# A change to a kernel

A Trainium2 kernel in raw Bass. Each change is traced through the code before it is run; then its result is given, and at the end why.

## The inputs

From the reference program:

~~~python
kernel_name = 'mk_adaln_d2_jaxref_r8_9ad184'
~~~

The reference program's inputs, by name, type and shape:

~~~text
L0_attn_x: float32 [8, 512, 128]
L0_ffn_shared_w1: float32 [512, 128]
L0_ffn_shared_b1: float32 [512]
L0_ffn_shared_w2: float32 [128, 512]
L0_ffn_shared_b2: float32 [128]
L0_ffn_router_w: float32 [8, 128]
L0_ffn_router_b: float32 [8]
L0_ffn_spec_w1: float32 [8, 512, 128]
L0_ffn_spec_b1: float32 [8, 512]
L0_ffn_spec_w2: float32 [8, 128, 512]
L0_ffn_spec_b2: float32 [8, 128]
L0_c: float32 [8, 128]
L0_wmod: float32 [128, 768]
L1_attn_W_qkv: float32 [16, 128, 24]
L1_attn_W_out: float32 [16, 8, 128]
L1_ffn_wf: float32 [128, 128]
L1_ffn_uf: float32 [128, 128]
L1_ffn_bf: float32 [128]
L1_ffn_wi: float32 [128, 128]
L1_ffn_ui: float32 [128, 128]
L1_ffn_bi: float32 [128]
L1_ffn_wc: float32 [128, 128]
L1_ffn_uc: float32 [128, 128]
L1_ffn_bc: float32 [128]
L1_ffn_wo: float32 [128, 128]
L1_ffn_uo: float32 [128, 128]
L1_ffn_bo: float32 [128]
L1_ffn_in_c: float32 [128]
L1_c: float32 [8, 128]
L1_wmod: float32 [128, 768]
~~~

## The kernel

This version passes the check below. Parts that the changes do not touch are left out, as marked.

~~~python
from contextlib import ExitStack
import numpy as np
import concourse.bass as bass
from concourse import mybir
F32 = mybir.dt.float32
F32R = mybir.dt.float32r
BF16 = mybir.dt.bfloat16
ALU = mybir.AluOpType
ACT = mybir.ActivationFunctionType
AX_X = mybir.AxisListType.X
P = 128
NB = 8
S = 512
D = 128
NT = S // P
NE = 9
NR = NE - 1
FF = 512
NC = FF // P
NU = NE * NC
VCH = (3,)
LAG = 3
RING = 6
NH = 16
HD = D // NH
LN_EPS = 1e-5
SIM_EPS = 1e-8
TINY = 1e-37
BIG = 1e30
NPART = 3
KROWS = NPART * NPART * HD
KMAX = KROWS + NPART
VW = 32
FG = 4
MAX_UNITS = [(0, (0, 1, 2, 3)), (1, (0, 1)), (1, (2, 3))] + [(t, (n,)) for t in (2, 3) for n in range(4)]
NM = NH // 4 * len(MAX_UNITS)
UNITS = [u for n in (0, 2) for u in (((n, 0, 0),), ((n, 1, 0), (n, 3, 3 * P)), ((n + 1, 0, 0),),
                                     ((n + 1, 1, 0), (n + 1, 3, 3 * P)), ((n, 2, 0), (n + 1, 2, 2 * P)))]
# ... lines 39 to 46 stand in the diff
A_TH, A_HT, A_COMB, A_RBC, A_EXP, A_OT = 5, 7, 10, 13, 19, 25
P_RSTD1, P_NORM, P_RSTD2 = 1, 8, 28
Y_AT = 8
def wait_low(eng, s, b, i):
    e, c = divmod(i, NC)
    mine = [j for j in range(NC) if (j in VCH) == (c in VCH)]
    eng.wait_ge(s["glv" if c in VCH else "gl"], NE * len(mine) * b + len(mine) * e + mine.index(c) + 1)
class Chain:
    def __init__(self, eng, sem, per, start=0):
        self.eng, self.sem, self.per, self.start = eng, sem, per, start
        self.base, self.n = start, 0
    def batch(self, b):
        assert self.n in (0, self.per), (self.n, self.per)
        self.base, self.n = self.start + b * self.per, 0
    def did(self, ins):
        ins.then_inc(self.sem, 1)
        self.n += 1
    def wait(self):
        self.eng.wait_ge(self.sem, self.base + self.n)
def layer0(nc, ins, X, modT, dram, out, stop):
    modrow_d, comb_d = dram("modrow_d", [NB, 4 * D]), dram("comb_d", [NR, S])
    with ExitStack() as ctx:
        def sb(name, shape, dt=F32):
            return ctx.enter_context(nc.sbuf_tensor(name, shape, dt))
        def sem(name):
            return ctx.enter_context(nc.semaphore("a_" + name))
# ... lines 73 to 97 left out
        th, w1st, w2nd = sb("th", [P, NT]), sb("w1st", [P, NT]), sb("w2nd", [P, NT])
# ... lines 99 to 104 left out
        PS = ctx.enter_context(nc.psum_tensor("PS", [P, 8, 512], F32))
        AUX = PS[:, 0, :]
        def dots_bank(j):
            return PS[:, 1 + j % 2, :]
        def g_bank(i):
            return PS[:, 3 + i % 3, :]
        def y_bank(e):
            return PS[:, 6 + e % 2, :]
        names = ("early weights modrow bc half tanhc silu modps modsb staged0 staged1 whi wlo x_in"
                 " dve_a dve_m pool_a stat rstd ntok htok hT_ps hT n2 rn diag rbc_ps rbc R dots sim E oT_ps oT"
                 " o_ps x1 n2tok h2_ps h2T split mm1 logit_ps top th comb combT_ps combT combd wb1 wb2"
# ... lines 116 to 123 left out
        def _(sp):
# ... lines 125 to 143 left out
            def share_weights(b):
# ... lines 145 to 147 left out
                if isinstance(b, int) and b == 0:
# ... lines 149 to 166 left out
        def _(pool):
# ... lines 168 to 208 left out
            def pair(b, after=True):
                for i in range(NU):
                    low_part(b, i)
                    if after:
# ... lines 213 to 226 left out
        def _(act):
            act.wait_ge(s["early"], EARLY)
            act.activation(silu[:, :, :], cT[:, :, :], ACT.Tanh, scale=0.5).then_inc(s["tanhc"], 1)
            def copy_hT(b):
                act.wait_ge(s["hT_ps"], b + 1)
                act.copy(hT[:, :], AUX).then_inc(s["hT"], 1)
# ... lines 233 to 235 left out
            def copy_norms(b):
                act.wait_ge(s["rbc_ps"], b + 1)
                act.copy(rbc[:, :], AUX).then_inc(s["rbc"], 1)
# ... lines 239 to 242 left out
            def copy_oT(b):
                act.wait_ge(s["oT_ps"], b + 1)
                act.copy(oT[:, :], AUX).then_inc(s["oT"], 1)
            def router_tanh(b):
                act.wait_ge(s["top"], b + 1)
                act.activation(th[:, :], dm[:, :], ACT.Tanh, scale=0.5).then_inc(s["th"], 1)
            def copy_combT(b):
                act.wait_ge(s["combT_ps"], b + 1)
                act.copy(combT[:, :], PS[0:NR, 1, :]).then_inc(s["combT"], 1)
            def gelu(b, i):
                e, c = divmod(i, NC)
                act.wait_ge(s["mm1"], NU * b + i + 1)
                if not (isinstance(b, int) and b == 0 and i < RING):
# ... lines 256 to 258 left out
            for e in range(NE):
                act.wait_ge(s[f"staged{e % 2}"], 32 * (e // 2) + 32)
                act.copy(w1h[:, e, :], stage[:, e % 2, 0, :]).then_inc(s["whi"], 1)
                act.copy(w2h[:, e, :, :].rearrange("p c d -> p (c d)"), stage[:, e % 2, 1, :]).then_inc(s["whi"], 1)
# ... lines 263 to 270 left out
            def pair(b, after=True):
                for i in range(NU):
# ... lines 273 to 277 left out
                    if after:
# ... lines 279 to 291 left out
        def _(pe):
            pe.wait_ge(s["early"], EARLY)
            pe.wait_ge(s["silu"], 1)
            for bank, k0, k1 in ((1, 0, 4), (2, 4, 6)):
                pe.matmul(PS[0:NB, bank, 0:(k1 - k0) * D], silu[:, 0, :],
                          wmod[:, 0, k0:k1, :].rearrange("p k d -> p (k d)"), start=True, stop=True)
            for l in range(2):
                for k in range(6):
                    i = pe.matmul(PS[:, 3, (l * 6 + k) * NB:(l * 6 + k + 1) * NB], wmod[:, l, k, :], silu[:, l, :],
                                  start=True, stop=True)
            i.then_inc(s["modps"], 1)
            def transposes(src, ready, bank=0):
                for t in range(NT):
                    i = pe.transpose(PS[:, bank, t * P:(t + 1) * P], src[:, t, :], ident[:, :])
# ... lines 306 to 309 left out
            def dots(b, j):
# ... lines 311 to 313 left out
                if j == 0 and not (isinstance(b, int) and b == 0):
                    pe.wait_ge(s["combT"], b)
                pe.matmul(dots_bank(j), hT[:, j * P:(j + 1) * P], hT[:, :], start=True, stop=True).then_inc(s["dots"], 1)
            def share_norms(b):
                pe.wait_ge(s["diag"], b + 1)
                pe.wait_ge(s["hT"], b + 1)
                for t in range(NT):
                    i = pe.matmul(PS[:, 0, t * P:(t + 1) * P], ones[:, :], diag[:, t, :], start=True, stop=True)
                i.then_inc(s["rbc_ps"], 1)
            def attend(b, j):
                pe.wait_ge(s["E"], NT * b + j + 1)
                i = pe.matmul(AUX, h_tok[:, j, :], R[:, j, :], start=(j == 0), stop=(j == NT - 1))
# ... lines 326 to 333 left out
            def router(b):
                pe.wait_ge(s["h2T"], b + 1)
                for t in range(NT):
                    i = pe.matmul(PS[:, 1, t * NR:(t + 1) * NR], h2T[:, t * P:(t + 1) * P], rw[:, :],
                                  start=True, stop=True)
                i.then_inc(s["logit_ps"], 1)
            def transpose_comb(b):
                pe.wait_ge(s["comb"], b + 1)
                for t in range(NT):
                    i = pe.transpose(PS[0:NR, 1, t * P:(t + 1) * P], comb[:, t, :], ident[:, :])
# ... lines 344 to 347 left out
            def first_product(b, i):
# ... lines 349 to 351 left out
                if isinstance(b, int) and b == 0 and c == 0:
                    pe.wait_ge(s["wlo"], e + 1)
                if not (isinstance(b, int) and b == 0 and i < 3):
# ... lines 355 to 359 left out
            def second_product(b, i):
                e, c = divmod(i, NC)
                wait_low(pe, s, b, i)
                if c == 0 and not (isinstance(b, int) and b == 0 and e < 2):
# ... lines 364 to 378 left out
            def pair(b, before=True, after=True):
                for i in range(NU):
# ... lines 381 to 387 left out
                    if before and i == T_Z:
                        transpose_z(b - 1)
                    if after:
# ... lines 391 to 394 left out
                        if T_DOTS <= i < T_DOTS + NT:
                            if before and i == T_DOTS + 1:
# ... lines 397 to 408 left out
            pair(0, before=False)
            with pe.Fori(1, NB - 1) as b:
                pair(b)
            pair(NB - 1, after=False)
            transpose_z(NB - 1)
        @block.vector
        def _(dve):
# ... lines 416 to 418 left out
            first.did(dve.scalar_tensor_tensor(out=silu[:, :, :], in0=silu[:, :, :], scalar=1.0, in1=cT[:, :, :],
                                               op0=ALU.add, op1=ALU.mult))
            first.wait()
            dve.tensor_scalar(silu[:, :, :], silu[:, :, :], 0.5, None, ALU.mult).then_inc(s["silu"], 1)
            dve.wait_ge(s["modps"], 1)
            def gate(dst, src, mag):
                first.did(dve.tensor_scalar(dst, src, 0.0, 2.0, ALU.is_ge, ALU.mult))
                first.wait()
                first.did(dve.scalar_tensor_tensor(out=mag, in0=dst, scalar=-1.0, in1=src, op0=ALU.add, op1=ALU.mult))
# ... lines 428 to 430 left out
                return dve.scalar_tensor_tensor(out=dst, in0=dst, scalar=-1.0, in1=mag, op0=ALU.add, op1=ALU.mult)
            ps_row = PS[0:NB, 1:3, :].rearrange("p a (k d) -> p (a k) d", d=D)
            dve.tensor_copy(modrow[:, 0, :], ps_row[:, 0, :])
            dve.tensor_scalar(modrow[:, 1, :], ps_row[:, 1, :], 1.0, None, ALU.add)
            gate(modrow[:, 2, :], ps_row[:, 2, :], rmag[:, 0, :]).then_inc(s["modsb"], 1)
            gate(modrow[:, 3, :], ps_row[:, 5, :], rmag[:, 1, :]).then_inc(s["modsb"], 1)
            ps_T = PS[:, 3, 0:12 * NB].rearrange("p (l k b) -> p l k b", l=2, k=6)
            for k in (0, 3):
                dve.tensor_copy(modT[:, :, k, :], ps_T[:, :, k, :])
                first.did(dve.tensor_scalar(modT[:, :, k + 1, :], ps_T[:, :, k + 1, :], 1.0, None, ALU.add))
                i = gate(modT[:, :, k + 2, :], ps_T[:, :, k + 2, :], gmag[:, :, :])
# ... lines 442 to 449 left out
            def statistics(src):
                for t in range(NT):
                    dve.bn_stats(stats[:, t, :], src[:, t, :])
                dve.drain()
                for t in range(NT):
                    i = dve.bn_aggr(mv[:, t, :], stats[:, t, :])
                i.then_inc(s["stat"], 1)
            def normalize(src, nth, b):
                dve.wait_ge(s["rstd"], 2 * b + nth)
                dve.wait_ge(s["stat"], 2 * b + nth)
                for t in range(NT):
                    i = dve.tensor_scalar(n_tok[:, t, :], src[:, t, :], mv[:, t, 0:1], rstd[:, t:t + 1],
                                          ALU.subtract, ALU.mult)
                return i
            def start_tokens(b):
                ch.batch(b)
                dve.wait_ge(s["x_in"], 16 * b + 16)
                statistics(xs)
            def tokens(b):
                ch.did(normalize(xs, 1, b))
                ch.wait()
                ch.did(dve.tensor_tensor(h_tok[:, :, :], n_tok[:, :, :], rows(1, b), ALU.mult))
                ch.wait()
                dve.tensor_tensor(h_tok[:, :, :], h_tok[:, :, :], rows(0, b), ALU.add).then_inc(s["htok"], 1)
            def norm_diagonals(b):
                dve.wait_ge(s["rn"], b + 1)
                for t in range(NT):
                    i = dve.tensor_scalar(diag[:, t, :], ident[:, :], rn[:, t:t + 1], None, ALU.mult)
                i.then_inc(s["diag"], 1)
            def products_of_norms(b):
                dve.wait_ge(s["rbc"], b + 1)
                for j in range(NT):
                    i = dve.tensor_scalar(R[:, j, :], rbc[:, :], rn[:, j:j + 1], 1.0 / SIM_EPS, ALU.mult, ALU.min)
                i.then_inc(s["R"], 1)
            def similarities(b, j):
                dve.wait_ge(s["dots"], NT * b + j + 1)
                dve.wait_ge(s["R"], b + 1)
                dve.tensor_tensor(R[:, j, :], dots_bank(j), R[:, j, :], ALU.mult).then_inc(s["sim"], 1)
            def attention_out(b):
# ... lines 489 to 492 left out
                for t in range(NT):
                    i = dve.scalar_tensor_tensor(out=n_tok[:, t, :], in0=PS[:, 0, t * P:(t + 1) * P],
                                                 scalar=rsum[:, t:t + 1], in1=h_tok[:, t, :], op0=ALU.mult, op1=ALU.add)
                ch.did(i)
                ch.wait()
                ch.did(dve.tensor_tensor(n_tok[:, :, :], n_tok[:, :, :], rows(2, b), ALU.mult))
# ... lines 499 to 501 left out
                statistics(x1)
                ch.did(dve.tensor_scalar(X[:, b, :, :], x1[:, :, :], 1.0, None, ALU.mult))
            def second_tokens(b):
                normalize(x1, 2, b).then_inc(s["n2tok"], 1)
            def second_modulation(b):
                dve.wait_ge(s["h2_ps"], b + 1)
                dve.tensor_scalar(h2T[:, :], AUX, modT[:, 0, 4, bass.ds(b, 1)], modT[:, 0, 3, bass.ds(b, 1)], ALU.mult,
                                  ALU.add).then_inc(s["h2T"], 1)
            def split_h2(b):
                dve.wait_ge(s["h2T"], b + 1)
                if not (isinstance(b, int) and b == 0):
# ... lines 513 to 520 left out
            def first_largest(sel, src, top):
# ... lines 522 to 526 left out
                mo.did(dve.tensor_tensor(key[:, :, :], key[:, :, :], ranks, ALU.mult))
# ... lines 528 to 531 left out
            def route_first(b):
                mo.batch(b)
                dve.wait_ge(s["logit_ps"], b + 1)
                mo.did(dve.tensor_tensor(L[:, :, :], PS[:, 1, 0:NT * NR].rearrange("p (t e) -> p t e", t=NT),
                                         rb[:, :].unsqueeze(1).broadcast_to([P, NT, NR]), ALU.add))
                first_largest(sel1, L, m1)
            def route_second(b):
                mo.wait()
                mo.did(dve.scalar_tensor_tensor(out=Lb[:, :, :], in0=sel1[:, :, :], scalar=-BIG, in1=L[:, :, :],
                                                op0=ALU.mult, op1=ALU.add))
# ... lines 542 to 544 left out
            def route_weights(b):
                dve.wait_ge(s["th"], b + 1)
                dve.tensor_scalar(w1st[:, :], th[:, :], 0.5, 0.5, ALU.mult, ALU.add)
                mo.did(dve.tensor_scalar(w2nd[:, :], th[:, :], -0.5, 0.5, ALU.mult, ALU.add))
                mo.wait()
                mo.did(dve.tensor_tensor(sel1[:, :, :], sel1[:, :, :], each(w1st), ALU.mult))
                mo.did(dve.tensor_tensor(sel2[:, :, :], sel2[:, :, :], each(w2nd), ALU.mult))
                mo.wait()
                dve.tensor_tensor(comb[:, :, :], sel1[:, :, :], sel2[:, :, :], ALU.add).then_inc(s["comb"], 1)
            def high_part(b, i):
                dve.wait_ge(s["g"], NU * b + i + 1)
                if not (isinstance(b, int) and b == 0 and i < RING):
# ... lines 557 to 562 left out
            def expert_out(b, e):
                dve.wait_ge(s["mm2"], NU * b + NC * (e + 1))
                if e == 0:
                    if not (isinstance(b, int) and b == 0):
# ... lines 567 to 572 left out
                dve.scalar_tensor_tensor(out=tmp[:, e % 2, :], in0=y_bank(e), scalar=b2[:, e:e + 1],
                                         in1=WB[:, e - 1, :], op0=ALU.add, op1=ALU.mult).then_inc(s["y_used"], 1)
            def finish(b):
                dve.wait_ge(s["z_ps"], b + 1)
                dve.tensor_tensor(z_tok[:, :, :], PS[:, 2, :].rearrange("p (t d) -> p t d", t=NT), rows(3, b),
                                  ALU.mult).then_inc(s["z_used"], 1)
# ... lines 579 to 592 left out
            def pair(b, before=True, after=True):
                for i in range(NU):
# ... lines 595 to 601 left out
                    if before and i == V_Z:
                        finish(b - 1)
                    if after:
# ... lines 605 to 624 left out
                if after:
                    split_h2(b + 1)
                expert_out(b, NE - 1)
            pair(0, before=False)
            with dve.Fori(1, NB - 1) as b:
                pair(b)
            pair(NB - 1, after=False)
            finish(NB - 1)
def layer1(nc, ins, out, X, modT, dram, stop):
    q_d, k_d = dram("q_d", [NPART, HD, NH, S], BF16), dram("k_d", [NPART, NPART, HD, NH, S], BF16)
    mx_d, o_d = dram("mx_d", [NPART, NH * S], BF16), dram("o_d", [2, P, S])
    with ExitStack() as ctx:
        def sb(name, shape, dt=F32):
            return ctx.enter_context(nc.sbuf_tensor(name, shape, dt))
        def sem(name):
            return ctx.enter_context(nc.semaphore("b_" + name))
# ... lines 641 to 644 left out
        wsum, yscale = sb("wsum", [P, 1]), sb("yscale", [P, NB])
        gw, gbias, gbh = sb("gw", [P, 8, D]), sb("gbias", [P, 5]), sb("gbh", [P, 2])
        half, eps = sb("halfb", [P, NT]), sb("epsb", [P, NT])
        stat3, mv3, rstd3 = sb("stat3", [P, NT, 6]), sb("mv3", [P, NT, 2]), sb("rstd3", [P, NT])
        n3 = sb("n3", [P, NT, D])
        h3 = sb("h3", [P, S])
        qf, kf, left = sb("qf", [P, S]), sb("kf", [P, S]), sb("left", [P, S])
        q3, k3 = sb("q3", [P, NPART, S], BF16), sb("k3", [P, NPART, S], BF16)
        QST, KST = sb("QST", [KMAX, 2, NH, S], BF16), sb("KST", [KMAX, 2, NH, S], BF16)
        VA = sb("VA", [P, 2, NT, NH, VW])
        nm = sb("nm", [P, 2, NH, NT])
        nmT, nleft = sb("nmT", [NH * NT, P]), sb("nleft", [NH * NT, P])
        nm3 = sb("nm3", [NH * NT, NPART, P], BF16)
        W = sb("W", [P, 2, UG, S])
        OT = sb("OT", [P, 2, S])
        Z, rz, zT = sb("Z", [P, HD + 1, S // HD]), sb("rz", [P, S // HD]), sb("zT", [P, S])
        stat4, mv4, rstd4 = sb("stat4", [P, NT, 6]), sb("mv4", [P, NT, 2]), sb("rstd4", [P, NT])
        n4 = sb("n4", [P, NT, D])
        h4 = sb("h4", [P, S])
        gates, cst = sb("gates", [P, 3, S]), sb("cst", [P, S])
        keep, new = sb("keep", [P, S]), sb("new", [P, S])
        XO, cu = sb("XO", [P, NB, S]), sb("cu", [P, S])
        PS = ctx.enter_context(nc.psum_tensor("PB", [P, 8, S], F32))
        AUX = PS[:, 0, :]
# ... lines 669 to 675 stand in the diff
        loads = [(eye[:, :], ins["ident"]), (wout[:, :], ins["wout"]),
                 (wq[:, :, :], ins["wq"]), (maskf[:, :, :], ins["mask"]), (gw[:, :, :], ins["gw"]),
                 (gbias[:, :], ins["gbias"])]
        LOADS = 16 * len(loads)
        def bodies(eng, body):
            body(0, 0, False, True, True)
            with eng.Fori(0, (NB - 4) // 2) as r:
                for k in range(2):
                    body(2 * r + k + 1, (k + 1) % 2, True, True, True)
            body(NB - 3, (NB - 3) % 2, True, True, True)
            body(NB - 2, (NB - 2) % 2, True, True, False)
            body(NB - 1, (NB - 1) % 2, True, False, False)
        @block.sync
        def _(sp):
            for dst, src in loads:
                sp.dma_start(dst, src).then_inc(s["loads"], 16)
            sp.wait_ge(s["const"], 1)
            for par in range(2):
# ... lines 694 to 699 stand in the diff
                for sq in range(NPART):
                    sp.dma_start(k_d[:, sq].rearrange("s h n q -> (h n) s q"), k3[:, :, :]).then_inc(s["kd"], 16)
            def stack(b, par):
                if not (isinstance(b, int) and b < 2):
                    sp.wait_ge(s["sT"], NV * (b - 1))
                sp.wait_ge(s["qd"], 16 * b + 16)
                for sk in range(NPART):
                    sp.dma_start(QST[sk * NPART * HD:(sk + 1) * NPART * HD, par, :, :].rearrange("p n q -> p (n q)"),
                                 q_d.rearrange("s h n q -> (s h) (n q)")).then_inc(s["qst"], 16)
                sp.wait_ge(s["kd"], 48 * b + 48)
                sp.dma_start(KST[0:KROWS, par, :, :].rearrange("p n q -> p (n q)"),
                             k_d.rearrange("k s h n q -> (k s h) (n q)")).then_inc(s["qst"], 16)
            def share_maxima(b, par):
                sp.wait_ge(s["nm3"], b + 1)
# ... lines 714 to 738 stand in the diff
                for k in range(FG):
                    sp.wait_ge(s["fin"], FG * r + k + 1)
                    sp.dma_start(out[FG * r + k].rearrange("(t p) d -> p t d", p=P),
                                 X[:, FG * r + k, :, :]).then_inc(s["store"], 16)
            sp.wait_ge(s["store"], 16 * NB)
        @block.gpsimd
        def _(pool):
            pool.memset(half[:, :], -0.5)
            pool.memset(eps[:, :], LN_EPS)
            pool.memset(one[:, :], 1.0)
            pool.memset(nm[:, :, :, :], 0.0)
            pool.memset(ones16[:, :], 1.0).then_inc(s["const"], 1)
            pool.memset(VA[:, :, :, :, :], 0.0).then_inc(s["zero"], 1)
            pool.wait_ge(s["zero"], 1)
            for j in range(4):
                c = (j % 3) * (HD + 1) + HD
                i = pool.memset(VA[:, :, :, 4 * j:4 * j + 4, c:c + 1].rearrange("p a k n o -> p (a k) (n o)"), 1.0)
            i.then_inc(s["zero"], 1)
            ch = Chain(pool, s["pool_b"], 1)
            ch4 = Chain(pool, s["dve_p"], 1)
            def inverse_root(ch, dst, src, ready):
                ch.did(pool.tensor_tensor(dst, src, eps[:, :], ALU.add))
                ch.wait()
                pool.tensor_tensor(dst, dst, half[:, :], ALU.pow).then_inc(ready, 1)
            def rstd_third(b):
                ch.batch(b)
                pool.wait_ge(s["st3"], b + 1)
                inverse_root(ch, rstd3[:, :], mv3[:, :, 1], s["rs3"])
            def rstd_fourth(b):
                ch4.batch(b)
                pool.wait_ge(s["st4"], b + 1)
                inverse_root(ch4, rstd4[:, :], mv4[:, :, 1], s["rs4"])
            pool.wait_ge(s["const"], 1)
            rstd_third(0)
            rstd_third(1)
            def body(b, par, before, after, ahead):
                if before:
                    rstd_fourth(b - 1)
                if ahead:
                    rstd_third(b + 2)
            bodies(pool, body)
            rstd_fourth(NB - 1)
        @block.scalar
        def _(act):
            act.wait_ge(s["loads"], LOADS)
            def copy_q(b):
                act.wait_ge(s["q_ps"], b + 1)
                act.activation(qf[:, :], AUX, ACT.Copy, scale=float(HD) ** -0.5).then_inc(s["qf"], 1)
            def copy_k(b):
                act.wait_ge(s["k_ps"], b + 1)
                act.copy(kf[:, :], AUX).then_inc(s["kf"], 1)
            def exps(b, v):
                j = v // UG
                act.wait_ge(s["sT"], NV * b + v + 1)
# ... lines 793 to 798 stand in the diff
                    act.activation(XO[:, b, :], AUX, ACT.Identity, bias=gbias[:, 3:4]).then_inc(s["xo"], 1)
                    return
                act.activation(gates[:, k, :], AUX, ACT.Tanh, bias=gbh[:, k:k + 1] if k < 2 else gbias[:, 2:3],
                               scale=0.5 if k < 2 else 1.0).then_inc(s["gate"], 1)
            for b in range(2):
                copy_q(b)
                copy_k(b)
            def body(b, par, before, after, ahead):
                for v in range(NV):
                    exps(b, v)
                    if before and v in GATES:
                        gate(b - 1, GATES.index(v))
                    if ahead and v == C_Q:
# ... lines 812 to 817 stand in the diff
            act.wait_ge(s["cu_ps"], 1)
            act.copy(cu[:, :], PS[:, 4, :]).then_inc(s["cu"], 1)
            with act.Fori(0, NB // FG) as r:
                for k in range(FG):
                    act.wait_ge(s["pre"], FG * r + k + 1)
                    act.activation(W[:, 0, k, :], W[:, 0, k, :], ACT.Tanh).then_inc(s["th"], 1)
        @block.tensor
        def _(pe):
            pe.wait_ge(s["loads"], LOADS)
            pe.wait_ge(s["const"], 1)
            pe.matmul(PS[:, 0, 0:1], wout[:, :], one[:, :], start=True, stop=True).then_inc(s["wsum"], 1)
            def tiles(v):
                return v[:, :].rearrange("p (t q) -> p t q", t=NT)
            def transposes(bank, src, ready):
                for t in range(NT):
                    i = pe.transpose(bank[:, t * P:(t + 1) * P], src[:, t, :], eye[:, :])
                i.then_inc(ready, 1)
# ... lines 835 to 841 stand in the diff
                pe.matmul(AUX, wq[:, 0, :], h3[:, :], start=True, stop=True).then_inc(s["q_ps"], 1)
            def project_k(b):
# ... lines 844 to 850 stand in the diff
            def row_scores(b, par, u):
                g4, (t, heads) = u // len(MAX_UNITS), MAX_UNITS[u % len(MAX_UNITS)]
                if u == 0:
                    pe.wait_ge(s["qst"], 64 * b + 64)
                if u >= 2:
                    pe.wait_ge(s["mx"], NM * b + u - 1)
                cols = (t + 1) * P
                for i, n in enumerate(heads):
                    n += 4 * g4
                    c0 = i * cols
                    bank = PS[:, 1 + u % 2, :]
                    pe.matmul(bank[:, c0:c0 + cols], QST[0:KROWS, par, n, t * P:(t + 1) * P], KST[0:KROWS, par, n, 0:cols],
                              start=True, stop=False)
                    last = pe.matmul(bank[:, c0 + t * P:c0 + cols], eye16[:, :], mask16[:, :], start=False, stop=True)
                last.then_inc(s["sc"], 1)
            def transpose_maxima(b):
                pe.wait_ge(s["mx"], NM * b + NM)
                pe.transpose(PS[:, 0, 0:P], nm[:, :, :, :].rearrange("p a n t -> p (a n t)"), eye[:, :]).then_inc(s["nm_ps"], 1)
            def scores(b, par, v):
                if v == 0:
                    pe.wait_ge(s["mxs"], 16 * b + 16)
                    if not (isinstance(b, int) and b == 0):
                        pe.wait_ge(s["w"], NV * b)
                elif v >= 3:
                    pe.wait_ge(s["w"], NV * b + v - 2)
                for n, k, c0 in UNITS[v % UG]:
                    n += 4 * (v // UG)
                    bank, cols = PS[:, 3 + v % 3, :], (NT - k) * P
                    pe.matmul(bank[:, c0:c0 + cols], KST[:, par, n, k * P:(k + 1) * P], QST[:, par, n, k * P:S],
                              start=True, stop=False)
                    last = pe.matmul(bank[:, c0:c0 + P], eye16[:, :], maskT16[:, :], start=False, stop=True)
                last.then_inc(s["sT"], 1)
# ... lines 883 to 889 stand in the diff
                    for quad in range(4):
                        u, c0 = WHERE[quad, k]
                        last = pe.matmul(PS[32 * quad:32 * quad + 32, OUT[j // 3], k * P:S], VA[:, par, k, 4 * j + quad, :],
                                         W[:, j % 2, u, c0:c0 + (NT - k) * P], start=(k == 0 and j in (0, 3)),
                                         stop=(k == NT - 1 and j >= 2))
                last.then_inc(s["pv"], 1)
            def transpose_out(b):
                pe.wait_ge(s["zT"], b + 1)
                transposes(AUX, tiles(zT), s["x3_ps"])
            def transpose_fourth(b):
                pe.wait_ge(s["n4"], b + 1)
                transposes(AUX, n4, s["h4_ps"])
            def gate_sums(b, k):
                if k == 0:
                    pe.wait_ge(s["h4"], b + 1)
                    pe.wait_ge(s["c"], b + 1)
                else:
                    pe.wait_ge(s["gate"], 3 * b + k)
                i = pe.matmul(AUX, gw[:, 2 * k, :], h4[:, :], start=True, stop=(k == 3))
                if k < 3:
                    i = pe.matmul(AUX, gw[:, 2 * k + 1, :], cst[:, :], start=False, stop=True)
                i.then_inc(s["g_ps"], 1)
            pe.wait_ge(s["eyes"], 1)
            transpose_third(0)
            project_q(0)
# ... lines 915 to 927 stand in the diff
                    if v >= UG and (v - C_LAG) % UG == UG - 1:
                        values(b, par, (v - C_LAG) // UG)
                    if after and v == C_V:
                        project_v(b + 1)
                    if before and v == C_X3:
                        transpose_out(b - 1)
                    if before and v == C_H4:
                        transpose_fourth(b - 1)
                    if before and v in GATES:
                        gate_sums(b - 1, GATES.index(v))
                    if after and C_MAX <= v < C_MAX + NM // 2:
# ... lines 939 to 945 stand in the diff
                    if ahead and v == C_Q:
                        project_q(b + 2)
                    if ahead and v == C_K:
                        project_k(b + 2)
                values(b, par, 3)
            bodies(pe, body)
            transpose_out(NB - 1)
            transpose_fourth(NB - 1)
            for k in range(4):
                gate_sums(NB - 1, k)
            pe.wait_ge(s["c"], NB + 1)
            pe.matmul(PS[:, 4, :], gw[:, 7, :], cst[:, :], start=True, stop=True).then_inc(s["cu_ps"], 1)
            with pe.Fori(0, NB // FG) as r:
                for k in range(FG):
                    pe.wait_ge(s["hg"], FG * r + k + 1)
                    transposes(PS[:, k, :], W[:, 0, k, :].rearrange("p (t q) -> p t q", t=NT), s["f_ps"])
        @block.vector
        def _(dve):
            dve.wait_ge(s["loads"], LOADS)
            dve.tensor_copy(eye16[:, :], eye[:, :])
            dve.tensor_copy(mask16[:, :], maskf[:, 0, :])
            dve.tensor_copy(maskT16[:, :], maskf[:, 1, :])
            dve.tensor_scalar(gbh[:, :], gbias[:, 0:2], 0.5, None, ALU.mult).then_inc(s["eyes"], 1)
            dve.memset(cst[:, :], 0.0)
            dve.wait_ge(s["wsum"], 1)
            dve.tensor_copy(wsum[:, :], PS[:, 0, 0:1])
            dve.drain()
            dve.tensor_scalar(yscale[:, :], modT[:, 1, 2, :], wsum[:, 0:1], None, ALU.mult)
# ... lines 974 to 976 left out
            def statistics(b, stats, mv, ready):
                for t in range(NT):
                    dve.bn_stats(stats[:, t, :], X[:, b, t, :])
                dve.drain()
                for t in range(NT):
                    i = dve.bn_aggr(mv[:, t, :], stats[:, t, :])
                i.then_inc(ready, 1)
            def normalize(b, dst, mv, rstd, ready):
                for t in range(NT):
                    i = dve.tensor_scalar(dst[:, t, :], X[:, b, t, :], mv[:, t, 0:1], rstd[:, t:t + 1],
                                          ALU.subtract, ALU.mult)
                i.then_inc(ready, 1)
            def split(ch, parts, src, left, ready):
                ch.did(dve.tensor_copy(parts[:, 0, :], src))
                ch.wait()
                ch.did(dve.tensor_tensor(left, src, parts[:, 0, :], ALU.subtract))
                ch.wait()
                ch.did(dve.tensor_copy(parts[:, 1, :], left))
                ch.wait()
                dve.tensor_tensor(parts[:, 2, :], left, parts[:, 1, :], ALU.subtract).then_inc(ready, 1)
            def normalize_third(b):
                dve.wait_ge(s["rs3"], b + 1)
                dve.wait_ge(s["st3"], b + 1)
                normalize(b, n3, mv3, rstd3, s["n3"])
            def modulate(b, dst, bank, k, come, ready):
                dve.wait_ge(come, b + 1)
                dve.tensor_scalar(dst[:, :], bank, modT[:, 1, k + 1, bass.ds(b, 1)], modT[:, 1, k, bass.ds(b, 1)],
                                  ALU.mult, ALU.add).then_inc(ready, 1)
            def split_q(b):
                fr.batch(b)
                dve.wait_ge(s["qf"], b + 1)
                split(fr, q3, qf[:, :], left[:, :], s["q3"])
            def split_k(b):
                dve.wait_ge(s["kf"], b + 1)
                dve.wait_ge(s["q3"], b + 1)
                split(fr, k3, kf[:, :], left[:, :], s["k3"])
            def place_values(b, par):
                dve.wait_ge(s["v_ps"], b + 1)
                v_ps = AUX.rearrange("p (k n h) -> p k n h", k=NT, h=HD)
                for j in range(4):
                    c = (j % 3) * (HD + 1)
                    i = dve.tensor_copy(VA[:, par, :, 4 * j:4 * j + 4, c:c + HD], v_ps[:, :, 4 * j:4 * j + 4, :])
                i.then_inc(s["va"], 1)
            def maxima(b, u):
                g4, (t, heads) = u // len(MAX_UNITS), MAX_UNITS[u % len(MAX_UNITS)]
                dve.wait_ge(s["sc"], NM * b + u + 1)
                n0, k, cols = 4 * g4 + heads[0], len(heads), (t + 1) * P
                dve.tensor_reduce(nm[:, 0, n0:n0 + k, t], PS[:, 1 + u % 2, 0:k * cols].rearrange("p (k q) -> p k q", k=k),
                                  AX_X, ALU.max, negate=True).then_inc(s["mx"], 1)
            def split_maxima(b):
                dve.wait_ge(s["nm_ps"], b + 1)
                dve.tensor_copy(nmT[:, :], PS[0:NH * NT, 0, 0:P]).then_inc(s["nmT"], 1)
# ... lines 1029 to 1037 stand in the diff
                dve.drain()
                dve.scalar_tensor_tensor(out=zT[:, :].rearrange("p (r h) -> p h r", h=HD), in0=Z[:, 0:HD, :],
                                         scalar=yscale[:, bass.ds(b, 1)],
                                         in1=rz[:, :].unsqueeze(1).broadcast_to([P, HD, S // HD]),
                                         op0=ALU.mult, op1=ALU.mult).then_inc(s["zT"], 1)
            def add_attention(b):
                dve.wait_ge(s["x3_ps"], b + 1)
                dve.tensor_tensor(X[:, b, :, :], X[:, b, :, :], AUX.rearrange("p (t d) -> p t d", t=NT),
                                  ALU.add).then_inc(s["x3"], 1)
                dve.drain()
                statistics(b, stat4, mv4, s["st4"])
            def normalize_fourth(b):
                dve.wait_ge(s["rs4"], b + 1)
                dve.wait_ge(s["st4"], b + 1)
                normalize(b, n4, mv4, rstd4, s["n4"])
            def recur(b):
                rec.batch(b)
                dve.wait_ge(s["gate"], 3 * b + 3)
                dve.wait_ge(s["g_ps"], 4 * b + 3)
                rec.did(dve.scalar_tensor_tensor(out=keep[:, :], in0=gates[:, 0, :], scalar=1.0, in1=cst[:, :], op0=ALU.add, op1=ALU.mult))
                rec.did(dve.scalar_tensor_tensor(out=new[:, :], in0=gates[:, 1, :], scalar=1.0, in1=gates[:, 2, :], op0=ALU.add, op1=ALU.mult))
                rec.wait()
# ... lines 1060 to 1065 stand in the diff
                split_k(b)
            statistics(0, stat3, mv3, s["st3"])
            normalize_third(0)
            project(0)
            dve.wait_ge(s["zero"], 2)
# ... lines 1071 to 1080 stand in the diff
                if before:
                    scale_out(b - 1)
# ... lines 1083 to 1104 stand in the diff
            normalize_fourth(NB - 1)
            modulate(NB - 1, h4, AUX, 3, s["h4_ps"], s["h4"])
            recur(NB - 1)
            dve.wait_ge(s["cu"], 1)
            dve.wait_ge(s["xo"], NB)
            with dve.Fori(0, NB // FG) as r:
                for k in range(FG):
                    b = FG * r + k
                    dve.tensor_tensor(W[:, 0, k, :], XO[:, b, :], cu[:, :], ALU.add).then_inc(s["pre"], 1)
                for k in range(FG):
                    b = FG * r + k
                    dve.wait_ge(s["th"], b + 1)
                    dve.tensor_scalar(W[:, 0, k, :], W[:, 0, k, :], modT[:, 1, 5, bass.ds(b, 1)], None,
                                      ALU.mult).then_inc(s["hg"], 1)
                for k in range(FG):
                    b = FG * r + k
                    dve.wait_ge(s["f_ps"], b + 1)
                    dve.tensor_tensor(X[:, b, :, :], X[:, b, :, :], PS[:, k, :].rearrange("p (t d) -> p t d", t=NT),
                                      ALU.add).then_inc(s["fin"], 1)
def build(nc, ins, out, stop=None):
    with ExitStack() as ctx:
        X = ctx.enter_context(nc.sbuf_tensor("X", [P, NB, NT, D], F32))
        modT = ctx.enter_context(nc.sbuf_tensor("modT", [P, 2, 6, NB], F32))
        def dram(name, shape, dt=F32):
# ... lines 1129 to 1172 left out
~~~

## The check

Each version is built for the chip and then run in the instruction-level simulator with its race detector on. The run must end, and the outputs must be finite and agree with the reference within bounds. A version can fail by a data race, a semaphore race, a deadlock, NaN or inf, wrong values, a read of memory that it has not written, or a refusal by the build. The simulator fills memory that was never written with NaN and refuses most reads of bytes that still belong to an earlier tile.

## Change 1, to the kernel above

~~~diff
--- before.py
+++ after.py
@@ -39,8 +39,8 @@
 WHERE = {(n, k): (u, c) for u, pieces in enumerate(UNITS) for n, k, c in pieces}
 UG = len(UNITS)
 NV = NH // 4 * UG
-C_LAG, C_V, C_X3, C_H4, C_G0, C_G1, C_G2, C_G3, C_MAX, C_NM, C_H3, C_Q, C_K = 2, 1, 5, 9, 12, 14, 16, 18, 9, 33, 34, 36, 38
-D_REC, D_ST3, D_N3 = 20, 28, 34
+C_LAG, C_V, C_X3, C_H4, C_G0, C_G1, C_G2, C_G3, C_MAX, C_H3, C_Q, C_K, C_NM, C_OUT = 2, 1, 8, 12, 14, 16, 18, 20, 11, 24, 26, 28, 33, 33
+D_ST3, D_N3, D_GAP = 4, 16, 3
 T_ROUTER, T_H, T_Z, T_COMB, T_NORM, T_DOTS, T_ATT, T_O, T_N = 0, 6, 5, 9, 12, 13, 21, 26, 31
 V_START, V_ROUTE1, V_TOK, V_ROUTE2, V_ROUTE3, V_Z, V_DIAG, V_R, V_SIM, V_OUT, V_TOK2, V_MOD = (
     0, 1, 4, 3, 7, 6, 10, 14, 15, 26, 29, 32)
@@ -669,7 +669,7 @@
         OUT = (6, 7)
         GATES = (C_G0, C_G1, C_G2, C_G3)
         names = ("loads wsum const eyes zero onesrow st3 rs3 n3 h3_ps h3 q_ps qf k_ps kf q3 k3 qd kd qst v_ps va sc mx nm_ps"
-                 " nmT nm3 mxd mxs sT w pv po od z zT x3_ps x3 st4 rs4 n4 h4_ps h4 g_ps gate xo c cu_ps cu pre th hg"
+                 " nmT nm3 mxd mxs sT w pv po0 po1 od0 od1 z zT x3_ps x3 st4 rs4 n4 h4_ps h4 g_ps gate xo c cu_ps cu pre th hg"
                  " f_ps fin store pool_b dve_p dve_f dve_m dve_t").split()
         s = {n: sem(n) for n in names}
         block = ctx.enter_context(nc.Block())
@@ -694,6 +694,8 @@
                 sp.dma_start(KST[KROWS:KMAX, par, :, :],
                              ones16[:, :].unsqueeze(1).broadcast_to([NPART, NH, S])).then_inc(s["onesrow"], 16)
             def keep_parts(b):
+                if not (isinstance(b, int) and b == 0):
+                    sp.wait_ge(s["qst"], 64 * b)
                 sp.wait_ge(s["q3"], b + 1)
                 sp.dma_start(q_d.rearrange("s h n q -> (h n) s q"), q3[:, :, :]).then_inc(s["qd"], 16)
                 sp.wait_ge(s["k3"], b + 1)
@@ -714,25 +716,29 @@
                 sp.dma_start(mx_d.rearrange("s (k q) -> k s q", q=P), nm3[:, :, :]).then_inc(s["mxd"], 16)
                 sp.wait_ge(s["mxd"], 16 * b + 16)
                 sp.dma_start(QST[KROWS:KMAX, par, :, :].rearrange("p n q -> p (n q)"), mx_d).then_inc(s["mxs"], 16)
+            def keep_out(b, bank):
+                sp.wait_ge(s[f"po{bank}"], b + 1)
+                sp.dma_start(o_d[bank], OT[:, bank, :]).then_inc(s[f"od{bank}"], 16)
             def reshape_out(b, bank):
-                sp.wait_ge(s["po"], 2 * b + bank + 1)
-                sp.dma_start(o_d[bank], OT[:, bank, :]).then_inc(s["od"], 16)
-                sp.wait_ge(s["od"], 32 * b + 16 * bank + 16)
+                sp.wait_ge(s[f"od{bank}"], 16 * b + 16)
                 for n in (range(0, 12), range(12, NH))[bank]:
                     row = 32 * (n % 4) + (n // 4 % 3) * (HD + 1)
                     sp.dma_start(Z[n * HD:(n + 1) * HD, :, :],
                                  o_d[bank, row:row + HD + 1, :].rearrange("c (a r) -> a c r", a=HD)).then_inc(s["z"], 16)
             keep_parts(0)
             stack(0, 0)
+            keep_parts(1)
             share_maxima(0, 0)
-            keep_parts(1)
             def body(b, par, before, after, ahead):
                 if after:
                     stack(b + 1, 1 - par)
+                if ahead:
+                    keep_parts(b + 2)
+                keep_out(b, 0)
+                if after:
                     share_maxima(b + 1, 1 - par)
                 reshape_out(b, 0)
-                if ahead:
-                    keep_parts(b + 2)
+                keep_out(b, 1)
                 reshape_out(b, 1)
             bodies(sp, body)
             with sp.Fori(0, NB // FG) as r:
@@ -793,6 +799,9 @@
                 if v % UG == 0 and not (isinstance(b, int) and b == 0 and j < 2):
                     act.wait_ge(s["pv"], 4 * b + j - 1)
                 act.activation(W[:, j % 2, v % UG, :], PS[:, 3 + v % 3, :], ACT.Exp).then_inc(s["w"], 1)
+            def copy_out(b, bank):
+                act.wait_ge(s["pv"], 4 * b + 3 + bank)
+                act.copy(OT[:, bank, :], PS[:, OUT[bank], :]).then_inc(s[f"po{bank}"], 1)
             def gate(b, k):
                 act.wait_ge(s["g_ps"], 4 * b + k + 1)
                 if k == 3:
@@ -812,6 +821,9 @@
                         copy_q(b + 2)
                     if ahead and v == C_K:
                         copy_k(b + 2)
+                    if v == C_OUT:
+                        copy_out(b, 0)
+                copy_out(b, 1)
             bodies(act, body)
             for k in range(4):
                 gate(NB - 1, k)
@@ -835,7 +847,7 @@
             def transpose_third(b):
                 pe.wait_ge(s["n3"], b + 1)
                 if not (isinstance(b, int) and b == 0):
-                    pe.wait_ge(s["nmT"], b)
+                    pe.wait_ge(s["xo"], b - 2) if not (isinstance(b, int) and b <= 2) else pe.wait_ge(s["va"], 1)
                 transposes(AUX, n3, s["h3_ps"])
             def project_q(b):
                 pe.wait_ge(s["h3"], b + 1)
@@ -844,7 +856,10 @@
                 pe.wait_ge(s["qf"], b + 1)
                 pe.matmul(AUX, wq[:, 1, :], h3[:, :], start=True, stop=True).then_inc(s["k_ps"], 1)
             def project_v(b):
-                pe.wait_ge(s["kf"], b + 1)
+                if isinstance(b, int) and b == 0:
+                    pe.wait_ge(s["kf"], 1)
+                else:
+                    pe.wait_ge(s["nmT"], b)
                 for t in range(NT):
                     i = pe.matmul(AUX[:, t * P:(t + 1) * P], h3[:, t * P:(t + 1) * P], wq[:, 2, :], start=True, stop=True)
                 i.then_inc(s["v_ps"], 1)
@@ -883,7 +898,7 @@
             def values(b, par, j):
                 pe.wait_ge(s["w"], NV * b + UG * (j + 1))
                 if j in (0, 3) and not (isinstance(b, int) and b == 0):
-                    pe.wait_ge(s["po"], 2 * b - 1 + j // 3)
+                    pe.wait_ge(s[f"po{j // 3}"], b)
                 if j == 0:
                     pe.wait_ge(s["va"], b + 1)
                 for k in range(NT):
@@ -915,13 +930,13 @@
             project_k(0)
             project_v(0)
             pe.wait_ge(s["onesrow"], 32)
-            for u in range(NM):
-                row_scores(0, 0, u)
-            pe.wait_ge(s["va"], 1)
-            transpose_maxima(0)
             transpose_third(1)
             project_q(1)
             project_k(1)
+            for u in range(NM):
+                row_scores(0, 0, u)
+            pe.wait_ge(s["kf"], 2)
+            transpose_maxima(0)
             def body(b, par, before, after, ahead):
                 for v in range(NV):
                     scores(b, par, v)
@@ -939,7 +954,7 @@
                         for u in range(2 * (v - C_MAX), 2 * (v - C_MAX) + 2):
                             row_scores(b + 1, 1 - par, u)
                     if after and v == C_NM:
-                        pe.wait_ge(s["xo"], b) if before else pe.wait_ge(s["va"], 2)
+                        pe.wait_ge(s["kf"], b + 3) if ahead else pe.wait_ge(s["xo"], b)
                         transpose_maxima(b + 1)
                     if ahead and v == C_H3:
                         transpose_third(b + 2)
@@ -1029,9 +1044,6 @@
                 mx.batch(b)
                 dve.wait_ge(s["nmT"], b + 1)
                 split(mx, nm3, nmT[:, :], nleft[:, :], s["nm3"])
-            def copy_out(b, bank):
-                dve.wait_ge(s["pv"], 4 * b + 3 + bank)
-                dve.tensor_scalar(OT[:, bank, :], PS[:, OUT[bank], :], 1.0, None, ALU.mult).then_inc(s["po"], 1)
             def scale_out(b):
                 dve.wait_ge(s["z"], 16 * NH * b + 16 * NH)
                 dve.reciprocal(rz[:, :], Z[:, HD, :])
@@ -1060,6 +1072,8 @@
                 rec.did(dve.tensor_tensor(keep[:, :], keep[:, :], new[:, :], ALU.add))
                 rec.wait()
                 dve.tensor_scalar(cst[:, :], keep[:, :], 0.5, None, ALU.mult).then_inc(s["c"], 1)
+            def met(v):
+                return min(2 * (v - C_MAX) + D_GAP, NM - 1)
             def project(b):
                 modulate(b, h3, AUX, 0, s["h3_ps"], s["h3"])
                 split_q(b)
@@ -1071,10 +1085,10 @@
             place_values(0, 0)
             statistics(1, stat3, mv3, s["st3"])
             normalize_third(1)
+            project(1)
             for u in range(NM):
                 maxima(0, u)
             split_maxima(0)
-            project(1)
             def body(b, par, before, after, ahead):
                 if after:
                     place_values(b + 1, 1 - par)
@@ -1083,22 +1097,23 @@
                     add_attention(b - 1)
                     normalize_fourth(b - 1)
                     modulate(b - 1, h4, AUX, 3, s["h4_ps"], s["h4"])
+                for u in range(NM):
+                    if after:
+                        maxima(b + 1, u)
+                    if before and u == met(C_G2):
+                        recur(b - 1)
+                    if ahead and u == D_ST3:
+                        statistics(b + 2, stat3, mv3, s["st3"])
+                    if ahead and u == D_N3:
+                        normalize_third(b + 2)
+                    if ahead and u == met(C_H3):
+                        modulate(b + 2, h3, AUX, 0, s["h3_ps"], s["h3"])
+                    if ahead and u == met(C_Q):
+                        split_q(b + 2)
+                    if ahead and u == met(C_K):
+                        split_k(b + 2)
                 if after:
-                    for u in range(NM):
-                        maxima(b + 1, u)
-                        if before and u == D_REC:
-                            recur(b - 1)
-                        if ahead and u == D_ST3:
-                            statistics(b + 2, stat3, mv3, s["st3"])
-                        if ahead and u == D_N3:
-                            normalize_third(b + 2)
                     split_maxima(b + 1)
-                else:
-                    recur(b - 1)
-                copy_out(b, 0)
-                if ahead:
-                    project(b + 2)
-                copy_out(b, 1)
             bodies(dve, body)
             scale_out(NB - 1)
             add_attention(NB - 1)
~~~

### Trace

1. The hunks, in the diff's order.
 - Constants: C_X3=8, C_H4=12, gates at 14/16/18/20, C_MAX=11, C_H3/C_Q/C_K=24/26/28, C_NM=C_OUT=33; D_ST3=4, D_N3=16, D_GAP=3.
 - Names: `po`, `od` become `po0 po1 od0 od1`.
 - `keep_parts`: a new wait on `qst` before `q_d`/`k_d` are rewritten.
 - SP: `keep_out` split from `reshape_out` (`OT`, `o_d`, `Z`); prologue and body reordered.
 - ACT: gains `copy_out` (banks 6, 7 to `OT`).
 - PE: waits of `transpose_third`, `project_v`, `values`, `transpose_maxima` (bank 0, 6, 7); prologue puts batch 1's projections before `row_scores(0)`.
 - DVE: `copy_out` removed, `met` added, `project(1)` moved before `maxima(0, u)`, the body's projection work spread over the `u` loop.

2. Numbers. `UNITS` has 10 entries, so UG=10 and NV=40. `MAX_UNITS` has 11, so NM=44, and row scores run at v=11..32, two per v. `values` j=0,1,2 fall at v=11,21,31, and j=3 after the loop. met(18)=17, met(24)=29, met(26)=33, met(28)=37.

3. `q_d` and `k_d`. Each `stack` adds 3*16+16=64 to `qst`. `keep_parts(1)` waits 64, after `stack(0)`. In body b, `keep_parts(b + 2)` waits 64(b+2), exactly stacks 0..b+1, all issued earlier by SP. No later increment can fill that count. The DRAM buffers are closed by `sp.wait_ge(s["qst"], 64 * b)`.

4. `OT`, `o_d`, `Z` reuse. ACT writes `OT[:, 0, :]` in body b at v=33 with only `pv >= 4b+3` in the function. Can the DMA of batch b-1 still be reading it? ACT ran `gate(b-1, 0)` at v=14, which waits `g_ps`; PE's `gate_sums` waits `h4`; DVE's `h4` follows `scale_out(b-1)`, which waits `z` at 256b; those DMAs were issued after SP's `od0` and `od1` waits. The old reads, the old `o_d` reads and the old `Z` reads all precede. For b=0 there is no earlier reader. `od0` and `od1` each have one DMA outstanding, so 16b+16 is unambiguous.

5. Banks 6 and 7. `values(b, ., 0)` waits `po0 >= b` and j=3 waits `po1 >= b`, each incremented by ACT's copy of batch b-1. ACT's wait for pv=4b+3 at v=33 needs PE's v=31, which needs w=40b+30, already done by ACT. An ACT copy from PSUM to SBUF is legal. This closes.

6. Bank 0 in the body. `project_v(b+1)` waits nmT=b+1, so `split_maxima(b)` has read it. `transpose_out` waits `zT`, which follows `place_values` on DVE. `transpose_third(b+2)` waits xo=b, the last gate read of batch b-1. In body 0 it waits only `va >= 1`, although `place_values(1)` gives va=2; but it also waits n3=3, and `normalize_third(2)` comes after `place_values(1)` and the drain inside `statistics(2, ...)`. `transpose_maxima(b+1)` waits kf=b+3, the last ACT read; at b=6, xo=6 covers `gate(5)`. At b=7 there is none. Closed.

7. Deadlock between PE and DVE. At v=24 PE issues rows 26, 27 and then `transpose_third`. DVE modulates after maximum 29, available at v=25. At v=26 row 31 needs 30 maxima (0..29), done before that modulate; `project_q` then needs `h3`, which DVE gives with no further row. `split_q` at u=33 needs v=27's rows, and `split_k` at u=37 needs v=29's, past `project_k` at 28. `recur` at u=17 needs row 17 at v=19, with `g_ps` of k=2 from v=18; k=3 at v=20 waits only ACT's gates. In body 7 `recur(6)` still runs, since the `u` loop is unconditional. No cycle is found.

8. `q3` and `k3` in the body. Sources of the SP DMAs are `q3[:, :, :]` and `k3[:, :, :]`. DVE's `split_q(b)` waits only `qf`, and `split_k(b)` only `kf` and `q3`; neither waits `qd` or `kd`. What protects the DMA's read of batch b+1 from the write of batch b+2? `split_q(b+2)` at u=33 follows `maxima(b+1, 0)`, which waits `sc`; PE's `row_scores` at u=0 waits `pe.wait_ge(s["qst"], 64 * b + 64)` for that batch, and `stack` waited for all of `qd` and `kd` first. The body is ordered by the maxima.

9. The same buffers in the prologue. Formerly `maxima(0, u)` came before `project(1)`, giving that order. Now DVE runs `project(0)`, the `zero` wait, `place_values(0, 0)`, `statistics(1, ...)`, `normalize_third(1)`, then `project(1)`. SP, after q3=1, issues `sp.dma_start(q_d..., q3[:, :, :])`, and after k3=1 three DMAs from `k3`. Does anything carry their completion to `split_q(1)`?
 - `qf >= 2`: ACT's `copy_q(1)` waits `q_ps` 2, from PE's `project_q(1)`.
 - PE reaches that after `onesrow` 32, whose DMAs SP issued before `keep_parts(0)`, and after `transpose_third(1)`, waiting `n3` 2 and `va` 1. `row_scores(0)` with its `qst` wait now stands below.
 - `project_q(1)` waits `h3` 2, from DVE's own `modulate(1, ...)`.
 - `place_values(0, 0)` waits `v_ps` 1, from PE's `project_v(0)`, waiting `kf` 1. The `zero` and `rs3` waits come from the Pool engine, which waits on neither `qd` nor `kd`.
 Only SP waits for `qd` and `kd`, inside `stack(0, 0)`, and SP's next signal back is `qst`, not yet consumed by PE.

10. So `dve.tensor_copy(parts[:, 0, :], src)` of batch 1 overwrites `q3[:, 0, :]`, and `split_k(1)` overwrites `k3`, with no path from completion of batch 0's DMA reads. The Trainium skill's DMA page makes the full completion semaphore the evidence that a transfer is finished; elapsed time on DVE is none. Each `k3` copy has many runs and three DMAs are queued, so the window may be real as well as formal. Lines 974 to 976 are left out, but they stand ahead of `statistics`, in the setup before batch 0's projection, and the functions called later are printed.

11. Remaining places. `h3` is rewritten by `modulate(1)` after `place_values(0, 0)` has waited `v_ps`. `qf` and `kf` of batch 1 are written only after DVE has gone past `split_k(0)` to `normalize_third(1)`. The `fr` count remains three plus three per batch. `nm3` rewrites follow `mxs` through PE's scores. These close.

12. Weighing. The body's order, banks and counts hold. The one fault is the prologue's write-after-read on `q3` and `k3`: the moved `project(1)` lost the `sc`/`qst` chain. It is unordered on every schedule and arises before the first body, so a happens-before race detector should meet it first. The forecast is a data race; the remaining doubt is whether the detector counts pairs that finish apart in simulated time.

Verdict before the run: it fails with a data race (chance of passing: 13 in 100).

### Result

The version failed with a data race.

~~~text
RaceCondition: Single-core race (core 0)
WRITE(q3) without proper synchronization with prior op READ(q3) that updates b_qd to 16, but this WRITE only waited on b_qd >= 0. The prior op is SDMA packets on HWDGE queue of SP (qSPDynamicHW) engines 0,1,2,3,4,5,6,7,8,9,10,11,12,13,14,15 (#69 on engine 0).
Prior Instruction I-3424 :  SP DMACopy wait:S[b_q3]>=1 out=[dt.bfloat16@q_d_set:[[512, 128], [65536, 3], [1, 512]]] in=[dt.bfloat16@q3_set:[[1536, 128], [512, 3], [1, 512]]] queue=qSPDynamicHW mode=Copy oob_is_err=True cce_op=AluOpType.bypass single_packet=False ant_dge_precooked=True  update:S[b_qd]+=16
Current Instruction I-7897 : DVE TensorCopy wait:S[b_qf]>=2 out=[dt.bfloat16@q3_set:[[1536, 128], [1, 512]]] in=[dt.float32@qf_set:[[512, 128], [1, 512]]]  update:S[b_dve_f]++1
~~~

## Trying a fix

Steps 9 and 10 found it: the message's I-7897 is batch 1's first copy of `split_q`, with `b_qf` at 2, over `q3` while I-3424, raising `b_qd` to 16, may still read it. A repair must give DVE `qd` 16 and, for `k3`, `kd` 48 before `project(1)`.

~~~diff
--- before.py
+++ after.py
@@ -1086,4 +1086,6 @@
             statistics(1, stat3, mv3, s["st3"])
             normalize_third(1)
+            dve.wait_ge(s["qd"], 16)
+            dve.wait_ge(s["kd"], 48)
             project(1)
             for u in range(NM):
~~~

The counts are exactly batch 0's one `q3` DMA and three `k3` DMAs. They need only `q3` 1 and `k3` 1, already given by `project(0)`, so no deadlock follows. Batch 1's increments need `q3` 2 and `k3` 2, which come after the waits, so the counts are not ambiguous. Body batches keep the order through `sc` and `qst`. The remaining risk is a second fault hidden behind the first in the reordered body. Chance of passing: 85 in 100.

The patched version passed the check.

The run confirms that the missing order was on batch 0's reads and that no second fault stood behind it in the simulator; the patched version was not run on a chip. The patch cures both pairs. "before `project(1)`" is earlier than a repair must be: `kd` 48 is owed to `split_k(1)`, so `modulate` and `split_q(1)` lose their overlap with the `k3` reads. "They need only" omits SP's `const` wait, which closes no cycle.

## Why change 1 failed

The deciding rule comes from the message and the Trainium skill's DMA page: only the full completion count shows a transfer finished. In the earlier kernel `maxima(0, u)` stood ahead of `project(1)`. It waited `sc`, which PE raised after its `qst` wait, and SP issued the stack's DMAs after its own waits for `q3`'s and `k3`'s reads. A chip has the same unordered overwrite, so batch 0's stored parts could be corrupted; how often was not measured.

The trace in hindsight. The forecast before the first run was right, and step 9 decided it: it followed `qf`, `h3`, `v_ps`, `zero` and `rs3` back and found none carrying `qd` to `split_q(1)`. Recounted, these hold: `stack` adds 64 to `qst`, row scores fill v=11..32, the `met` values are 17, 29, 33 and 37, and `scale_out(b - 1)` waits 256b.

Step 10 leaned on lines 974 to 976 being setup, which the message fits. The report bears out step 12's forecast. It leaves open whether the detector counts pairs that finish apart in simulated time, since the message objects to the missing wait and gives no times.

The patched version bears out steps 3 to 8 and 11 as far as the simulator goes. Step 8 is included because both added waits stand in the prologue, so the body still rests on the printed `sc` and `qst` waits. The `k3` half of steps 9 and 10 follows from the printed code but was never reported by a run, and no run tested its wait alone.

To carry over. When a prologue is reordered so that a producer's second batch runs ahead of a consumer loop, check whether that loop's waits were the only path from the outstanding DMA reads of a single-buffered source to its next write. Check the prologue apart from the loop body, where the same order may still hold.
